# Spreading the bias-table build (parts 1 to 3) over the first pair's matrix products

A Trainium2 kernel in raw Bass, reviewed for correctness before it was run.

## The reference

~~~python
import numpy as np
import jax
import jax.numpy as jnp
def _softmax(x, axis=-1):
    return jax.nn.softmax(x, axis=axis)
def _gelu(x):
    return jax.nn.gelu(x, approximate=True)
def _silu(x):
    return jax.nn.silu(x)
def _sigmoid(x):
    return jax.nn.sigmoid(x)
def _layernorm(x, axis=-1, eps=1e-05):
    m = jnp.mean(x, axis=axis, keepdims=True)
    v = jnp.var(x, axis=axis, keepdims=True)
    return (x - m) / jnp.sqrt(v + eps)
def _scatter_add(tgt, idx, src, axis=0):
    return tgt.at[idx].add(src)
def _segment_sum(src, seg, n):
    return jax.ops.segment_sum(src, seg, n)
kernel_name = 'mk_adaln_ffn_d1_seqx_r4_fa0594'
def setup_inputs(seed: int=0):
    np.random.seed(seed)
    _w = jnp.asarray
    def _rec_inputs():
        import jax
        import jax.numpy as jnp
        _rk = jax.random.key(seed)
        x = -0.000125 + 0.9999 * jax.random.normal(jax.random.fold_in(_rk, 1), (32, 64, 1024), jnp.float32)
        _lenS = 64 - jax.random.randint(jax.random.fold_in(_rk, 7), (32,), 0, max(1, 64 // 4) + 1, jnp.int32)
        _lenS2 = 64 - jax.random.randint(jax.random.fold_in(_rk, 8), (32,), 0, max(1, 64 // 4) + 1, jnp.int32)
        cond_128 = 0.0061147 + 1.02565 * jax.random.normal(jax.random.fold_in(_rk, 11), (32, 128), jnp.float32)
        return (x, cond_128)
    x, cond_128 = _rec_inputs()
    def _L0_cond_setup():
        import jax, jax.numpy as jnp
        import numpy as np
        K = 8
        T = 1.0
        D_EMBD = 128
        IN_C = 64
        OUT_C = 64
        BS = 32
        H = 1024
        HID = 128
        key = jax.random.key(seed)
        ks = jax.random.split(key, 10)
        s = lambda fan_in: 1.0 / np.sqrt(fan_in)
        return {'x': jax.random.normal(ks[0], (BS, IN_C, H), dtype=jnp.float32), 'embedding': jax.random.normal(ks[1], (BS, D_EMBD), dtype=jnp.float32), 'W0': jax.random.normal(ks[2], (D_EMBD, HID), dtype=jnp.float32) * s(D_EMBD), 'b0': jnp.zeros((HID,), dtype=jnp.float32), 'W1': jax.random.normal(ks[3], (HID, HID), dtype=jnp.float32) * s(HID), 'b1': jnp.zeros((HID,), dtype=jnp.float32), 'W2': jax.random.normal(ks[4], (HID, K), dtype=jnp.float32) * s(HID), 'b2': jnp.zeros((K,), dtype=jnp.float32), 'weight': jax.random.normal(ks[5], (K, OUT_C, IN_C, 1), dtype=jnp.float32) * s(IN_C), 'bias_k': jax.random.normal(ks[6], (K, OUT_C), dtype=jnp.float32) * 0.1}
    _L0_cond_all = _L0_cond_setup()
    _L0_cond_in = {k: v for k, v in _L0_cond_all.items() if k in ('W0', 'b0', 'W1', 'b1', 'W2', 'b2', 'weight', 'bias_k')}
    del _L0_cond_all
    def _L0_ffn_setup():
        import jax, jax.numpy as jnp
        import numpy as np
        E = 8
        R = 8
        DIN = 1024
        DOUT = 1024
        TOP_K = 2
        SCALING = 2.0
        def _moe_lora(xf, gate_W, A, B):
            gate_probs = jax.nn.softmax(xf @ gate_W.T, axis=-1)
            weights, sel = jax.lax.top_k(gate_probs, TOP_K)
            weights = weights / jnp.sum(weights, axis=-1, keepdims=True)
            T = xf.shape[0]
            w_dense = jnp.zeros((T, E), xf.dtype).at[jnp.arange(T)[:, None], sel].add(weights)
            h = jnp.einsum('td,erd->ter', xf, A)
            h = h * (w_dense[:, :, None] * SCALING)
            return jnp.einsum('ter,eor->to', h, B)
        key = jax.random.key(seed)
        k0, k1, k2, k3, k4 = jax.random.split(key, 5)
        x = jax.random.normal(k0, (4, 512, DIN), jnp.float32)
        W_base = jax.random.normal(k1, (DOUT, DIN), jnp.float32) * 0.02
        gate_W = jax.random.normal(k2, (E, DIN), jnp.float32) * 0.02
        A = jax.random.normal(k3, (E, R, DIN), jnp.float32) * 0.02
        B = jax.random.normal(k4, (E, DOUT, R), jnp.float32) * 0.02
        return {'x': x, 'W_base': W_base, 'gate_W': gate_W, 'A': A, 'B': B}
    _L0_ffn_all = _L0_ffn_setup()
    _L0_ffn_in = {k: v for k, v in _L0_ffn_all.items() if k in ('W_base', 'gate_W', 'A', 'B')}
    del _L0_ffn_all
    return {'x': x, 'cond_128': cond_128, 'L0_cond_W0': _L0_cond_in['W0'], 'L0_cond_b0': _L0_cond_in['b0'], 'L0_cond_W1': _L0_cond_in['W1'], 'L0_cond_b1': _L0_cond_in['b1'], 'L0_cond_W2': _L0_cond_in['W2'], 'L0_cond_b2': _L0_cond_in['b2'], 'L0_cond_weight': _L0_cond_in['weight'], 'L0_cond_bias_k': _L0_cond_in['bias_k'], 'L0_ffn_W_base': _L0_ffn_in['W_base'], 'L0_ffn_gate_W': _L0_ffn_in['gate_W'], 'L0_ffn_A': _L0_ffn_in['A'], 'L0_ffn_B': _L0_ffn_in['B']}
def reference(x, cond_128, L0_cond_W0, L0_cond_b0, L0_cond_W1, L0_cond_b1, L0_cond_W2, L0_cond_b2, L0_cond_weight, L0_cond_bias_k, L0_ffn_W_base, L0_ffn_gate_W, L0_ffn_A, L0_ffn_B):
    import jax
    import jax.numpy as jnp
    def _L0_cond_ref(x, embedding, W0, b0, W1, b1, W2, b2, weight, bias_k):
        import jax, jax.numpy as jnp
        import numpy as np
        K = 8
        T = 1.0
        D_EMBD = 128
        IN_C = 64
        OUT_C = 64
        BS = 32
        H = 1024
        HID = 128
        h = jax.nn.gelu(embedding @ W0 + b0, approximate=False)
        h = jax.nn.gelu(h @ W1 + b1, approximate=False)
        att = jax.nn.softmax((h @ W2 + b2) / T, axis=-1)
        agg_w = jnp.einsum('bk,koi->boi', att, weight[..., 0])
        agg_b = att @ bias_k
        out = jnp.einsum('boi,bih->boh', agg_w, x) + agg_b[:, :, None]
        return out
    def _L0_ffn_ref(x, W_base, gate_W, A, B):
        import jax, jax.numpy as jnp
        import numpy as np
        E = 8
        R = 8
        DIN = 1024
        DOUT = 1024
        TOP_K = 2
        SCALING = 2.0
        def _moe_lora(xf, gate_W, A, B):
            gate_probs = jax.nn.softmax(xf @ gate_W.T, axis=-1)
            weights, sel = jax.lax.top_k(gate_probs, TOP_K)
            weights = weights / jnp.sum(weights, axis=-1, keepdims=True)
            T = xf.shape[0]
            w_dense = jnp.zeros((T, E), xf.dtype).at[jnp.arange(T)[:, None], sel].add(weights)
            h = jnp.einsum('td,erd->ter', xf, A)
            h = h * (w_dense[:, :, None] * SCALING)
            return jnp.einsum('ter,eor->to', h, B)
        xf = x.reshape(-1, x.shape[-1])
        out = xf @ W_base.T + _moe_lora(xf, gate_W, A, B)
        return out.reshape(*x.shape[:-1], DOUT)
    x = x + _L0_ffn_ref(_L0_cond_ref(x, cond_128, L0_cond_W0, L0_cond_b0, L0_cond_W1, L0_cond_b1, L0_cond_W2, L0_cond_b2, L0_cond_weight, L0_cond_bias_k), L0_ffn_W_base, L0_ffn_gate_W, L0_ffn_A, L0_ffn_B)
    return x
_drawn_inputs = setup_inputs
def setup_inputs(seed=0):
    import zlib
    import numpy as np
    out = dict(_drawn_inputs(seed))
    spreads = {'L0_cond_b0': (0.0, 0.722), 'L0_cond_b1': (0.0, 0.458), 'L0_cond_b2': (0.0, 0.415)}
    factors = {'L0_ffn_gate_W': 3.503, 'L0_ffn_A': 3.034, 'L0_ffn_B': 3.038}
    for name, (base, spread) in spreads.items():
        noise = np.random.default_rng([zlib.crc32(name.encode()), seed]).standard_normal(out[name].shape)
        drawn = base * np.exp(spread * noise) if base else spread * noise
        out[name] = jnp.asarray(drawn.astype(out[name].dtype))
    for name, factor in factors.items():
        out[name] = (out[name] * factor).astype(out[name].dtype)
    return out
~~~

## The kernel before

This version passed the check below.

Parts that the change does not touch are left out, as marked.

~~~python
import concourse.bass as bass
from concourse import mybir
from contextlib import ExitStack
F32 = mybir.dt.float32
F32R = mybir.dt.float32r
U32 = mybir.dt.uint32
I32 = mybir.dt.int32
ACT = mybir.ActivationFunctionType
ALU = mybir.AluOpType
AX = mybir.AxisListType
P = 128
BATCH, CH, D = 32, 64, 1024
TOK = BATCH * CH
TILES = TOK // P
PAIRS = TILES // 2
KC = D // P
HALF = D // 2
HC = KC // 2
K = 8
E, R = 8, 8
ER = E * R
SCALING = 2.0
HID = 128
GZ = E + ER
GW = 2 * GZ
OG = P // K // 2
NG = CH // OG
REP = P // K
AGG_BANK = 2
BLK = HC * HALF
PIECE = BLK // 2
C_EMB, C_W0, C_W1, C_W2 = 0, 32, 160, 288
C_B0, C_B1, C_B2 = 296, 297, 298
C_MLP = 306
C_BK = 306
C_WL = C_BK + CH
C_ALL = C_WL + NG * P
BT = 512
BIAS_PARTS = TOK // BT
B21, B11, B12, B22 = range(4)
W_BLOCKS = [(1, 0), (0, 0), (0, 1), (1, 1)]
G_LOW, G_HIGH, G_DIFF = range(3)
SLOT_A12, SLOT_A11, SLOT_A21, SLOT_A22 = 0, 1, 2, 3
SLOT_S1, SLOT_S2, SLOT_S4, SLOT_S3 = 2, 0, 1, 2
GATE_STEPS = 17
UNITS = 2 * TILES
def build(nc, x, wq, gq, bt, small, out):
    x_t = x.rearrange("b c h -> (b c) h").rearrange("(t p) h -> t p h", p=P)
    out_t = out.rearrange("b c h -> (b c) h").rearrange("(t p) h -> t p h", p=P)
    with ExitStack() as ctx:
        def sb(name, shape, dt=F32):
            return ctx.enter_context(nc.sbuf_tensor(name, shape, dt))
        def ps(name):
            return ctx.enter_context(nc.psum_tensor(name, [P, 512], F32))
        def sem(name):
            return ctx.enter_context(nc.semaphore(name))
# ... lines 57 to 120 left out
        lora_t = sb("lora_t", [P, 2, P], F32R)
        x_ps, y2_ps, z_ps, w_ps = ps("x_ps"), ps("y2_ps"), ps("z_ps"), ps("w_ps")
        y_ps = [ps(f"y_ps{h}") for h in range(2)]
        g_ps = ps("g_ps")
        t_ps = ps("t_ps")
        agg_ps = [z_ps, x_ps, w_ps, y2_ps]
        mlp_loaded = sem("mlp_loaded")
        par_loaded = sem("par_loaded")
# ... lines 129 to 140 left out
        mlp_g = sem("mlp_g")
        att_step = sem("att_step")
        att_exped = sem("att_exped")
        att_mm = sem("att_mm")
        diag_ready = sem("diag_ready")
        bias_in_ready = sem("bias_in_ready")
        bias_mm = sem("bias_mm")
        bias_ready = sem("bias_ready")
        agg_mm = sem("agg_mm")
        agg_ready = sem("agg_ready")
# ... lines 151 to 323 left out
        def _(act):
# ... lines 325 to 342 left out
                                         agg[rows, bass.ds(2 * p + i, 1), :].rearrange("p t c -> p (t c)"),
                                         ACT.Copy).then_inc(blk_hi_ready, 1)
            def y_high(slot, p, n, free=None):
                if free is not None:
                    act.wait_ge(prod_done, free)
                act.wait_ge(y_ready, 4 * p + n + 1)
                nc.scalar.activation(op_hi[:, slot, :], y32[:, n // 2, unit_half(n), :],
                                     ACT.Copy).then_inc(op_hi_ready, 1)
            def s_high(slot, src, ready, free):
                act.wait_ge(prod_done, free)
                act.wait_ge(s_ready, ready)
                nc.scalar.activation(op_hi[:, slot, :], src, ACT.Copy).then_inc(op_hi_ready, 1)
            def ratio_exp(p):
                for i in range(2):
                    act.wait_ge(gate_step, GATE_STEPS * p + 4 + i)
                    nc.scalar.activation(ratio[:, i, :], top[:, i, 0:1], ACT.Exp, bias=top[:, i, 1:2],
                                         scale=-1.0).then_inc(ratio_ready, 1)
            def lora_copy(p, first=False):
                act.wait_ge(lora_t_mm, p + 1)
                if not first:
                    act.wait_ge(lora_done, 4 * p)
                nc.scalar.activation(lora_t[:, :, :].rearrange("p i c -> p (i c)"), t_ps[:, 0:2 * P],
                                     ACT.Copy).then_inc(lora_t_ready, 1)
            def bias_copy(n, bank):
                act.wait_ge(bias_mm, n + 1)
                nc.scalar.activation(bias[:, n * BT:(n + 1) * BT], bank[:, 0:BT], ACT.Copy).then_inc(bias_ready, 1)
            def step(p, more=True, first=False):
                base = first_prod(p)
                if more:
                    x_high(p + 1, 1)
                    block_high(p + 1, 1)
                y_high(SLOT_A22, p, 2, base)
                s_high(SLOT_S1, s12[:, 0, :], 4 * (p - 1) + 1, base)
                if first:
                    act.wait_ge(t_step, 16)
                    t_high(t2_hi, t2)
                s_high(SLOT_S2, s12[:, 1, :], 4 * (p - 1) + 2, base + 1)
                s_high(SLOT_S4, y32[:, 0, 1, :], 4 * (p - 1) + 4, base + 2)
                if more:
                    x_high(p + 1, 2)
                s_high(SLOT_S3, y32[:, 1, 0, :], 4 * (p - 1) + 3, base + 3)
                ratio_exp(p)
                if more:
                    x_high(p + 1, 3)
                    y_high(SLOT_A12, p + 1, 0, base + 5)
                    if more is True:
                        block_high(p + 2, 0)
                        x_high(p + 2, 0)
                    y_high(SLOT_A11, p + 1, 1, base + 6)
                lora_copy(p)
            nc.scalar.preload_act_table(ACT.Gelu)
            act.wait_ge(mlp_loaded, 16)
            for layer, at in ((0, C_B0), (1, C_B1)):
                act.wait_ge(mlp_mm, layer + 1)
                nc.scalar.activation(act_g[:, layer, :], t_ps[:, BATCH * layer:BATCH * (layer + 1)], ACT.Gelu,
                                     bias=par[:, at:at + 1]).then_inc(mlp_g, 1)
            nc.scalar.preload_act_table(ACT.Exp)
            act.wait_ge(att_step, 1)
            nc.scalar.activation(att_exp[:, :], t_ps[0:BATCH, 64:64 + K], ACT.Exp, bias=att_max[:, 0:1],
                                 accum_out=att_sum[:, 0:1]).then_inc(att_exped, 1)
            x_high(0, 0, first=True)
            x_high(0, 1, first=True)
            act.wait_ge(g_loaded, 16)
            for i in range(2):
                nc.scalar.activation(g_w[:, i, :, 0:GZ], g_raw[:, HC * i:HC * (i + 1), :],
                                     ACT.Copy).then_inc(g_hi_ready, 1)
            for g in range(NG // AGG_BANK):
                act.wait_ge(agg_mm, g + 1)
                n = AGG_BANK * OG
                src = agg_ps[g][:, 0:n * TILES].rearrange("p (o t) -> p t o", o=n)
                nc.scalar.activation(agg[:, :, n * g:n * (g + 1)], src, ACT.Copy).then_inc(agg_ready, 1)
            act.wait_ge(zeros_ready, 2)
            act.wait_ge(agg_ready, NG // AGG_BANK)
            block_high(0, 0, first=True)
            bias_copy(0, g_ps)
            block_high(0, 1, first=True)
            w_high(B21, 0)
            w_high(B21, 1)
            bias_copy(1, w_ps)
            y_high(SLOT_A12, 0, 0)
            y_high(SLOT_A11, 0, 1)
            bias_copy(2, y2_ps)
            bias_copy(3, t_ps)
            w_high(B11, 0)
            w_high(B11, 1)
            x_high(0, 2)
            x_high(0, 3)
            w_high(B12, 0)
            w_high(B12, 1)
            w_high(B22, 0)
            w_high(B22, 1)
            act.wait_ge(g_diff_ready, 1)
            nc.scalar.activation(g_w[:, G_DIFF, :, 0:GZ], g_diff[:, :, :], ACT.Copy).then_inc(g_hi_ready, 1)
            act.wait_ge(consts, 8)
            nc.scalar.activation(ident_r[:, :], ident[:, :], ACT.Copy).then_inc(ident_ready, 1)
            y_high(SLOT_A22, 0, 2)
            y_high(SLOT_A21, 0, 3)
            block_high(1, 0)
            x_high(1, 0)
            act.wait_ge(bt_loaded, 32)
            nc.scalar.activation(b_hi[:, :], b_raw[:, :], ACT.Copy).then_inc(b_hi_ready, 1)
            x_high(1, 1)
            block_high(1, 1)
            act.wait_ge(t_step, 4)
            act.wait_ge(g_lo_ready, 3)
            t_high(t1_hi, t1)
            x_high(1, 2)
            ratio_exp(0)
            act.wait_ge(t_step, 12)
            act.wait_ge(t_lo_ready, 2)
            t_high(t3_hi, t3)
            y_high(SLOT_A12, 1, 0, 4)
            x_high(1, 3)
            y_high(SLOT_A11, 1, 1, 4)
            act.wait_ge(t_step, 16)
            act.wait_ge(prod_done, 7)
            t_high(t4_hi, t4)
            block_high(2, 0)
            x_high(2, 0)
            lora_copy(0, first=True)
            step(1, first=True)
            with act.Fori(2, PAIRS - 2) as p:
                step(p)
            step(PAIRS - 2, more=1)
            step(PAIRS - 1, more=False)
        @block.vector
        def _(dve):
            def w_low(b, n):
                dve.wait_ge(w_hi_ready, 2 * b + n + 1)
                nc.vector.tensor_tensor(piece(w_lo[b], n), piece(w_raw[b], n), piece(w_hi[b], n).bitcast(F32),
                                        ALU.subtract).then_inc(w_lo_ready, 1)
            def t_low(dst, src, high, before):
                for n in range(2):
                    dve.wait_ge(t_hi_ready, before + n + 1)
                    nc.vector.tensor_tensor(piece(dst, n), piece(src, n), piece(high, n).bitcast(F32),
                                            ALU.subtract).then_inc(t_lo_ready, 1)
            def block_low(p, i):
                dve.wait_ge(blk_hi_ready, 4 * p + 2 * i + 2)
                for s in range(2):
                    rows = slice(CH * s, CH * (s + 1))
                    nc.vector.tensor_tensor(blk_lo[rows, i, rows],
                                            agg[rows, bass.ds(2 * p + i, 1), :].rearrange("p t c -> p (t c)"),
                                            blk_hi[rows, i, rows].bitcast(F32),
                                            ALU.subtract).then_inc(blk_lo_ready, 1)
            def y_bias(p, n):
                i, h = n // 2, unit_half(n)
                dve.wait_ge(y_mm, 4 * p + n + 1)
                cols = bass.ds((2 * p + i) * P, P)
                nc.vector.tensor_tensor(y32[:, i, h, :].rearrange("p (k c) -> p k c", c=P),
                                        y_ps[h][:, :].rearrange("p (k c) -> p k c", c=P),
                                        bias[:, None, cols].to_broadcast([P, HC, P]),
                                        ALU.add).then_inc(y_ready, 1)
            def op_low(slot, src, ready):
                dve.wait_ge(op_hi_ready, ready)
                nc.vector.tensor_tensor(op_lo[:, slot, :], src, op_hi[:, slot, :].bitcast(F32),
                                        ALU.subtract).then_inc(op_lo_ready, 1)
            def y_low(slot, n, ready):
                op_low(slot, y32[:, n // 2, unit_half(n), :], ready)
            def add_to(parity, i, h, bank):
                cols = x_nat[:, parity, i, half(h)]
                nc.vector.tensor_tensor(cols, bank[:, :], cols, ALU.add).then_inc(evac, 1)
            def gating(p, first=False):
                base = GATE_STEPS * p
                g_v = g_ps[:, 0:2 * GW].rearrange("p (i c) -> p i c", i=2)
                nc.vector.tensor_copy(zg[:, :, :], g_v[:, :, GZ:GW]).then_inc(gate_step, 1)
                dve.wait_ge(gate_step, base + 1)
                nc.vector.tensor_tensor(zg[:, :, 0:E], zg[:, :, 0:E], g_v[:, :, 0:E], ALU.add).then_inc(gate_step, 1)
                dve.wait_ge(gate_step, base + 2)
                nc.vector.tensor_tensor(zg[:, 0, E:GZ], zg[:, 0, E:GZ], g_v[:, 0, E:GZ],
                                        ALU.add).then_inc(gate_step, 1)
                for i in range(2):
                    nc.vector.max(top[:, i, :], zg[:, i, 0:E]).then_inc(gate_step, 1)
                dve.wait_ge(gate_step, base + 5)
                nc.vector.tensor_tensor(zg[:, 1, E:GZ], zg[:, 1, E:GZ], g_v[:, 1, E:GZ],
                                        ALU.add).then_inc(gate_step, 1)
                for i in range(2):
                    nc.vector.max_index(top_at[:, i, :], top[:, i, :], zg[:, i, 0:E]).then_inc(gate_step, 1)
                dve.wait_ge(ratio_ready, 2 * (p + 1))
# ... lines 521 to 550 left out
            def step(p, parity, j, more=True, first=False):
# ... lines 552 to 566 left out
                                        ALU.subtract).then_inc(s_ready, 1)
                op_low(SLOT_S1, s12[:, 0, :], op + 2)
                nc.vector.tensor_tensor(y32[:, 1, 0, :], y32[:, 0, 0, :], y32[:, 1, 0, :],
                                        ALU.subtract).then_inc(s_ready, 1)
                dve.wait_ge(s_ready, s + 2)
                nc.vector.tensor_tensor(y32[:, 0, 1, :], y32[:, 0, 1, :], s12[:, 1, :],
                                        ALU.subtract).then_inc(s_ready, 1)
                if more:
                    block_low(p + 1, 1)
                op_low(SLOT_S2, s12[:, 1, :], op + 3)
                dve.wait_ge(prod_done, prod + 2)
                dve.wait_ge(xn_loaded[parity], 32 * (j + 1))
                add_to(parity, 0, 0, x_ps)
                op_low(SLOT_S4, y32[:, 0, 1, :], op + 4)
                if first:
                    t_low(t2_lo, t2, t2_hi, 6)
                dve.wait_ge(prod_done, prod + 3)
                add_to(parity, 1, 1, y2_ps)
                op_low(SLOT_S3, y32[:, 1, 0, :], op + 5)
                if more:
                    dve.wait_ge(op_lo_ready, op + 4)
                    y_bias(p + 1, 0)
                dve.wait_ge(prod_done, prod + 4)
                gating(p)
                if more:
                    y_bias(p + 1, 1)
                dve.wait_ge(prod_done, prod + 5)
                add_to(parity, 0, 1, x_ps)
                if more:
                    y_low(SLOT_A12, 0, op + 6)
                    if more is True:
                        block_low(p + 2, 0)
                    y_low(SLOT_A11, 1, op + 7)
                dve.wait_ge(lora_done, 4 * p + 1)
                dve.wait_ge(evac, ev + 1)
                add_to(parity, 0, 0, z_ps)
                dve.wait_ge(lora_done, 4 * p + 2)
                dve.wait_ge(evac, ev + 3)
                add_to(parity, 0, 1, y2_ps)
                dve.wait_ge(lora_done, 4 * p + 3)
                add_to(parity, 1, 0, w_ps)
            dve.wait_ge(mlp_mm, 3)
            nc.vector.tensor_reduce(att_max[:, 0:1], t_ps[0:BATCH, 64:64 + K], AX.X, ALU.max,
                                    negate=True).then_inc(att_step, 1)
            dve.wait_ge(att_exped, 1)
            nc.vector.reciprocal(att_inv[:, :], att_sum[:, :]).then_inc(att_step, 1)
            dve.wait_ge(att_step, 2)
            nc.vector.tensor_scalar(att_rep[:, :, :], att_exp[:, None, :].to_broadcast([BATCH, REP, K]),
                                    att_inv[:, 0:1], None, ALU.mult).then_inc(att_step, 1)
            dve.wait_ge(att_mm, 1)
            nc.vector.tensor_copy(att_t[:, :], t_ps[:, 96:96 + BATCH]).then_inc(att_step, 1)
            dve.wait_ge(att_step, 4)
            dve.wait_ge(consts, 7)
            for s in range(2):
                rows = slice(CH * s, CH * (s + 1))
                att_s = att_t[rows, :].rearrange("p (t s) -> p t s", s=2)[:, :, s]
                nc.vector.tensor_tensor(att_diag[rows, :, :],
                                        group_mask[rows, OG * s:OG * (s + 1), None].to_broadcast([CH, OG, TILES]),
                                        att_s[:, None, :].to_broadcast([CH, OG, TILES]),
                                        ALU.mult).then_inc(diag_ready, 1)
            def bias_product(n):
                per = BATCH // BIAS_PARTS
                if n >= 2:
                    dve.wait_ge(bias_mm, n - 1)
                nc.vector.tensor_tensor(bias_in[:, n % 2, :].rearrange("k (b c) -> k b c", c=CH),
                                        att_t[0:K, n * per:(n + 1) * per, None].to_broadcast([K, per, CH]),
                                        par[0:K, None, C_BK:C_BK + CH].to_broadcast([K, per, CH]),
                                        ALU.mult).then_inc(bias_in_ready, 1)
            dve.wait_ge(par_loaded, 16)
            bias_product(0)
            bias_product(1)
            dve.wait_ge(g_hi_ready, 2)
            for i in range(2):
                nc.vector.tensor_tensor(g_w[:, i, :, GZ:GW], g_raw[:, HC * i:HC * (i + 1), :],
                                        g_w[:, i, :, 0:GZ].bitcast(F32), ALU.subtract).then_inc(g_lo_ready, 1)
            block_low(0, 0)
            block_low(0, 1)
            bias_product(2)
            bias_product(3)
            dve.wait_ge(bias_ready, 1)
            w_low(B21, 0)
            y_bias(0, 0)
            y_low(SLOT_A12, 0, 1)
            y_bias(0, 1)
            w_low(B21, 1)
            y_low(SLOT_A11, 1, 2)
            for n in range(2):
                w_low(B11, n)
            nc.vector.tensor_tensor(g_diff[:, :, :], g_raw[:, HC:KC, :], g_raw[:, 0:HC, :],
                                    ALU.subtract).then_inc(g_diff_ready, 1)
            for b in (B12, B22):
                for n in range(2):
                    w_low(b, n)
            y_bias(0, 2)
            y_low(SLOT_A22, 2, 3)
            y_bias(0, 3)
            y_low(SLOT_A21, 3, 4)
            dve.wait_ge(g_hi_ready, 3)
            nc.vector.tensor_tensor(g_w[:, G_DIFF, :, GZ:GW], g_diff[:, :, :], g_w[:, G_DIFF, :, 0:GZ].bitcast(F32),
                                    ALU.subtract).then_inc(g_lo_ready, 1)
            block_low(1, 0)
            dve.wait_ge(b_hi_ready, 1)
            nc.vector.tensor_tensor(b_lo[:, :], b_raw[:, :], b_hi[:, :].bitcast(F32),
                                    ALU.subtract).then_inc(b_lo_ready, 1)
            block_low(1, 1)
            t_low(t1_lo, t1, t1_hi, 0)
            dve.wait_ge(bias_ready, BIAS_PARTS)
            y_bias(1, 0)
            dve.wait_ge(expert_ready, 1)
            dve.wait_ge(prod_done, 6)
            gating(0, first=True)
            y_bias(1, 1)
            t_low(t3_lo, t3, t3_hi, 2)
            y_low(SLOT_A12, 0, 5)
            y_low(SLOT_A11, 1, 6)
            t_low(t4_lo, t4, t4_hi, 4)
            block_low(2, 0)
            dve.wait_ge(xn_loaded[0], 32)
            for n, (i, h, bank) in enumerate(((0, 0, z_ps), (0, 1, x_ps), (1, 0, w_ps), (1, 1, y2_ps))):
                dve.wait_ge(lora_done, n + 1)
                add_to(0, i, h, bank)
            step(1, 1, 0, first=True)
            with dve.Fori(1, PAIRS // 2 - 1) as j:
                step(2 * j, 0, j)
                step(2 * j + 1, 1, j)
            step(PAIRS - 2, 0, PAIRS // 2 - 1, more=1)
            step(PAIRS - 1, 1, PAIRS // 2 - 1, more=False)
            dve.wait_ge(prod_done, first_prod(PAIRS))
            dve.wait_ge(evac, first_evac(PAIRS) - 2)
            add_to(1, 1, 0, x_ps)
            dve.wait_ge(lora_done, 4 * PAIRS)
            add_to(1, 1, 1, x_ps)
        @block.tensor
        def _(pe):
            def gate_small(i, g, slot, k, low, start=False):
                cols = slice(k * P, (k + 1) * P)
                if low:
                    nc.tensor.matmul(g_ps[:, i * GW:i * GW + GZ], op_lo[:, slot, cols], g_w[:, g, k, 0:GZ],
                                     start=False, stop=False, skip_group_check=True)
                else:
                    nc.tensor.matmul(g_ps[:, i * GW:(i + 1) * GW], op_hi[:, slot, cols], g_w[:, g, k, :],
                                     start=start, stop=False, skip_group_check=True)
            def y_small(p, at):
                n, c, which = at // 12, at % 12 // 3, at % 3
                i, h = n // 2, unit_half(n)
                cols = slice(c * P, (c + 1) * P)
                if at % 12 == 0:
                    pe.wait_ge(x_lo_ready, 4 * p + n + 1)
                    if n % 2 == 0:
                        pe.wait_ge(blk_lo_ready, 4 * p + 2 * i + 2)
                    if not (isinstance(p, int) and 4 * p + n < 2):
                        pe.wait_ge(y_ready, 4 * p + n - 1)
                src = x_lo if which == 2 else x_hi
                by = blk_lo if which == 1 else blk_hi
                mm = nc.tensor.matmul(y_ps[h][:, cols], src[:, h, cols], by[:, i, :], start=(which == 0),
                                      stop=(which == 2), skip_group_check=True)
                if at % 12 == 11:
                    mm.then_inc(y_mm, 1)
            def product(dst, slot, high, low, start, between, by_piece=None):
                for k in range(HC):
                    cols = slice(k * P, (k + 1) * P)
                    w = slice(k * HALF, (k + 1) * HALF)
                    if by_piece is not None and k % 2 == 0:
                        pe.wait_ge(w_lo_ready, by_piece + k // 2 + 1)
                    nc.tensor.matmul(dst[:, :], op_hi[:, slot, cols], high[:, w], start=(start and k == 0),
                                     stop=False, skip_group_check=True)
                    between(3 * k)
                    nc.tensor.matmul(dst[:, :], op_hi[:, slot, cols], low[:, w], start=False, stop=False,
                                     skip_group_check=True)
                    between(3 * k + 1)
                    mm = nc.tensor.matmul(dst[:, :], op_lo[:, slot, cols], high[:, w], start=False, stop=False,
                                          skip_group_check=True)
                    if k == HC - 1:
                        mm.then_inc(prod_done, 1)
                    between(3 * k + 2)
            def lora_half(i, h, bank, between):
                nc.tensor.matmul(bank[:, :], lora_t[:, i, :], b_hi[:, half(h)], start=False, stop=False,
                                 skip_group_check=True)
                between(0)
                nc.tensor.matmul(bank[:, :], lora_t[:, i, :], b_lo[:, half(h)], start=False, stop=False,
                                 skip_group_check=True).then_inc(lora_done, 1)
                between(1)
            def transpose_lora(p, i):
                if i == 0:
                    pe.wait_ge(gate_step, GATE_STEPS * (p + 1))
                    if not isinstance(p, int):
                        pe.wait_ge(lora_t_ready, p)
                    elif p > 0:
                        pe.wait_ge(lora_t_ready, p)
                mm = nc.tensor.matmul(t_ps[:, i * P:(i + 1) * P],
                                      lora_split[:, i, :, :].rearrange("p a c -> p (a c)"), ident_r[:, :],
                                      start=True, stop=True, skip_group_check=True)
                if i == 1:
                    mm.then_inc(lora_t_mm, 1)
            def none(at):
                pass
            def step(p, more=True, first=False):
                prod, ev, op = first_prod(p), first_evac(p), first_op(p)
                def gates_and_y(i, g, slot, y_from, start):
                    def between(at):
# ... lines 767 to 791 left out
                pe.wait_ge(op_lo_ready, op + 2)
                if first:
                    pe.wait_ge(t_lo_ready, 2)
                product(y2_ps, SLOT_S1, t1_hi, t1_lo, True, gates_and_y(1, G_LOW, SLOT_S1, 8, True))
                if first:
                    pe.wait_ge(t_lo_ready, 6)
                    pe.wait_ge(g_lo_ready, 3)
                product(w_ps, SLOT_A22, t4_hi, t4_lo, True, gates_and_y(1, G_DIFF, SLOT_A22, 12, False))
                pe.wait_ge(op_lo_ready, op + 3)
                pe.wait_ge(evac, ev + 1)
                if first:
                    pe.wait_ge(t_lo_ready, 8)
                product(x_ps, SLOT_S2, t2_hi, t2_lo, False, only_y(16))
                pe.wait_ge(op_lo_ready, op + 4)
                pe.wait_ge(evac, ev + 2)
                def between_p3(at):
                    if at < 10:
                        only_y(28)(at)
                    else:
                        transpose_lora(p, at - 10)
                product(y2_ps, SLOT_S4, w_hi[B22], w_lo[B22], False, between_p3)
                pe.wait_ge(op_lo_ready, op + 5)
                pe.wait_ge(evac, ev + 3)
                def between_p7(at):
                    if at < 10:
                        only_y(38)(at)
                    if at == 4:
                        pe.wait_ge(lora_t_ready, p + 1)
                        lora_half(0, 0, z_ps, none)
                    if at == 6:
                        lora_half(0, 1, y2_ps, none)
                    if at == 8:
                        lora_half(1, 0, w_ps, none)
                product(x_ps, SLOT_S3, t3_hi, t3_lo, False, between_p7)
            def warm(n):
                for _ in range(n):
                    nc.tensor.matmul(y_ps[0][:, :], ones_r[:, :], ones_r[:, None, :].to_broadcast([P, 4, P]),
                                     start=True, stop=True)
            def bias_group(n, bank):
                pe.wait_ge(bias_in_ready, n + 1)
                nc.tensor.matmul(bank[:, 0:BT], ones[:, :], bias_in[:, n % 2, :],
                                 start=True, stop=True).then_inc(bias_mm, 1)
            pe.wait_ge(ones_ready, 1)
            warm(5)
            pe.wait_ge(mlp_loaded, 16)
            nc.tensor.matmul(t_ps[:, 0:BATCH], par[:, C_W0:C_W0 + HID], par[:, C_EMB:C_EMB + BATCH],
                             start=True, stop=True).then_inc(mlp_mm, 1)
            warm(1)
            pe.wait_ge(mlp_g, 1)
            nc.tensor.matmul(t_ps[:, BATCH:2 * BATCH], par[:, C_W1:C_W1 + HID], act_g[:, 0, :],
                             start=True, stop=True).then_inc(mlp_mm, 1)
            warm(2)
            pe.wait_ge(mlp_g, 2)
            pe.wait_ge(consts, 1)
            nc.tensor.matmul(t_ps[0:BATCH, 64:64 + K], act_g[:, 1, :], par[:, C_W2:C_W2 + K],
                             start=True, stop=False)
            nc.tensor.matmul(t_ps[0:BATCH, 64:64 + K], ones[0:1, 0:BATCH], par[0:1, C_B2:C_B2 + K],
                             start=False, stop=True).then_inc(mlp_mm, 1)
            warm(2)
            pe.wait_ge(att_step, 3)
            pe.wait_ge(consts, 5)
            nc.tensor.matmul(t_ps[:, 96:96 + BATCH], att_rep[:, :, :].rearrange("b o k -> b (o k)"),
                             ident32[:, :], start=True, stop=True).then_inc(att_mm, 1)
            warm(2)
            pe.wait_ge(par_loaded, 16)
            pe.wait_ge(diag_ready, 2)
            for g in range(NG):
                bank = agg_ps[g // AGG_BANK]
                at = g % AGG_BANK * OG * TILES
                mm = nc.tensor.matmul(bank[:, at:at + OG * TILES], par[:, C_WL + P * g:C_WL + P * (g + 1)],
                                      att_diag[:, :, :].rearrange("p o t -> p (o t)"), start=True, stop=True)
                if g % AGG_BANK == AGG_BANK - 1:
                    mm.then_inc(agg_mm, 1)
            bias_group(0, g_ps)
            warm(2)
            for at in range(24):
                y_small(0, at)
            pe.wait_ge(agg_ready, NG // AGG_BANK)
            bias_group(1, w_ps)
            bias_group(2, y2_ps)
            pe.wait_ge(att_step, 4)
            bias_group(3, t_ps)
            pe.wait_ge(op_lo_ready, 1)
            pe.wait_ge(g_lo_ready, 2)
            pe.wait_ge(bias_ready, 1)
            def between_q0(at):
                if at % 3 < 2:
                    gate_small(0, G_HIGH, SLOT_A12, at // 3, low=(at % 3 == 1), start=(at == 0))
                else:
                    y_small(0, 24 + at // 3)
            def between_q1(at):
                if at % 3 < 2:
                    gate_small(0, G_LOW, SLOT_A11, at // 3, low=(at % 3 == 1))
                else:
                    y_small(0, 28 + at // 3)
            def between_q3(at):
                if at < 4:
                    y_small(0, 44 + at)
                else:
                    y_small(1, at - 4)
            def between_q4(at):
                if at % 3 < 2:
                    gate_small(1, G_LOW, SLOT_A21, at // 3, low=(at % 3 == 1), start=(at == 0))
                else:
                    y_small(1, 8 + at // 3)
            def between_q5(at):
                if at % 3 < 2:
                    gate_small(1, G_HIGH, SLOT_A22, at // 3, low=(at % 3 == 1))
                else:
                    y_small(1, 12 + at // 3)
            def between_q7(at):
                if at < 10:
                    y_small(1, 28 + at)
                else:
                    transpose_lora(0, at - 10)
            product(z_ps, SLOT_A12, w_hi[B21], w_lo[B21], True, between_q0, by_piece=0)
            pe.wait_ge(op_lo_ready, 2)
            product(z_ps, SLOT_A11, w_hi[B11], w_lo[B11], False, between_q1, by_piece=2)
            product(x_ps, SLOT_A11, w_hi[B12], w_lo[B12], True, lambda at: y_small(0, 32 + at), by_piece=4)
            product(x_ps, SLOT_A12, w_hi[B22], w_lo[B22], False, between_q3, by_piece=6)
            pe.wait_ge(op_lo_ready, 4)
            pe.wait_ge(bias_ready, 4)
            product(w_ps, SLOT_A21, w_hi[B11], w_lo[B11], True, between_q4)
            product(w_ps, SLOT_A22, w_hi[B21], w_lo[B21], False, between_q5)
            product(y2_ps, SLOT_A21, w_hi[B12], w_lo[B12], True, lambda at: y_small(1, 16 + at))
            pe.wait_ge(ident_ready, 1)
            product(y2_ps, SLOT_A22, w_hi[B22], w_lo[B22], False, between_q7)
            pe.wait_ge(lora_t_ready, 1)
            pe.wait_ge(b_lo_ready, 1)
            for n, (i, h, bank) in enumerate(((0, 0, z_ps), (0, 1, x_ps), (1, 0, w_ps), (1, 1, y2_ps))):
                lora_half(i, h, bank, lambda at: y_small(1, 38 + 2 * n + at))
            y_small(1, 46)
            y_small(1, 47)
            step(1, first=True)
            with pe.Fori(2, PAIRS - 2) as p:
                step(p)
            step(PAIRS - 2)
            step(PAIRS - 1, more=False)
            pe.wait_ge(evac, first_evac(PAIRS) - 1)
            lora_half(1, 1, x_ps, none)
def kernel(**inputs):
    import numpy as np
    import concourse.bacc as bacc
    from concourse import mybir as mb
    from concourse.bass_utils import run_bass_kernel_spmd
    a = {k: np.asarray(v) for k, v in inputs.items()}
    wt = a["L0_ffn_W_base"].T.reshape(2, HC, P, 2, HALF).transpose(2, 0, 3, 1, 4).reshape(P, 2, 2, BLK)
    wq = np.stack([wt[:, i, j] for i, j in W_BLOCKS], axis=1).reshape(P, 4 * BLK)
    gq = np.concatenate([a["L0_ffn_gate_W"], a["L0_ffn_A"].reshape(ER, D)], axis=0).T
    gq = gq.reshape(KC, P, GZ).transpose(1, 0, 2).reshape(P, KC * GZ)
    bt = a["L0_ffn_B"].transpose(0, 2, 1).reshape(ER, D)
    small = np.zeros((P, C_ALL), np.float32)
    small[:, C_EMB:C_EMB + BATCH] = a["cond_128"].T
    small[:, C_W0:C_W0 + HID] = a["L0_cond_W0"]
    small[:, C_W1:C_W1 + HID] = a["L0_cond_W1"]
    small[:, C_W2:C_W2 + K] = a["L0_cond_W2"]
    small[:, C_B0] = a["L0_cond_b0"]
    small[:, C_B1] = a["L0_cond_b1"]
    small[0, C_B2:C_B2 + K] = a["L0_cond_b2"]
    small[0:K, C_BK:C_BK + CH] = a["L0_cond_bias_k"]
    wl = a["L0_cond_weight"].reshape(K, NG, OG, CH).transpose(2, 0, 1, 3).reshape(CH, NG, CH)
    for s in range(2):
        view = small[CH * s:CH * (s + 1), C_WL:C_ALL]
        for g in range(NG):
            view[:, P * g + CH * s:P * g + CH * (s + 1)] = wl[:, g]
    nc = bacc.Bacc("TRN2", target_bir_lowering=False, num_devices=1)
    arrays = {"x_in": a["x"], "wq_in": wq, "gq_in": gq, "bt_in": bt, "small_in": small}
    arrays = {k: np.ascontiguousarray(v) for k, v in arrays.items()}
    aps = [nc.dram_tensor(k, v.shape, mb.dt.from_np(v.dtype), kind="ExternalInput").ap() for k, v in arrays.items()]
    out = nc.dram_tensor("out_0", (BATCH, CH, D), mb.dt.float32, kind="ExternalOutput").ap()
    build(nc, *aps, out)
    r = run_bass_kernel_spmd(nc, [arrays], core_ids=[0])
    return r.results[0]["out_0"]
~~~

## The change

The per-token bias table is built in four parts of 512 columns, and only part 0 is needed by pairs 0 and 1. The change takes the PE products and ACT copies of parts 1, 2 and 3 out of the start-up path and puts them between the first pair's large products, in banks that are still idle. The last `bias_product` moves later on DVE, the PE waits on `bias_ready` are split per bank, and DVE waits for the whole table only before `step(1)`. The first large product can then start earlier with the arithmetic unchanged.

~~~diff
--- before.py
+++ after.py
@@ -417,29 +417,29 @@
             bias_copy(0, g_ps)
             block_high(0, 1, first=True)
             w_high(B21, 0)
             w_high(B21, 1)
-            bias_copy(1, w_ps)
             y_high(SLOT_A12, 0, 0)
             y_high(SLOT_A11, 0, 1)
-            bias_copy(2, y2_ps)
-            bias_copy(3, t_ps)
             w_high(B11, 0)
             w_high(B11, 1)
             x_high(0, 2)
             x_high(0, 3)
             w_high(B12, 0)
             w_high(B12, 1)
             w_high(B22, 0)
             w_high(B22, 1)
+            bias_copy(1, w_ps)
             act.wait_ge(g_diff_ready, 1)
             nc.scalar.activation(g_w[:, G_DIFF, :, 0:GZ], g_diff[:, :, :], ACT.Copy).then_inc(g_hi_ready, 1)
             act.wait_ge(consts, 8)
             nc.scalar.activation(ident_r[:, :], ident[:, :], ACT.Copy).then_inc(ident_ready, 1)
+            bias_copy(2, y2_ps)
             y_high(SLOT_A22, 0, 2)
             y_high(SLOT_A21, 0, 3)
             block_high(1, 0)
             x_high(1, 0)
+            bias_copy(3, t_ps)
             act.wait_ge(bt_loaded, 32)
             nc.scalar.activation(b_hi[:, :], b_raw[:, :], ACT.Copy).then_inc(b_hi_ready, 1)
             x_high(1, 1)
             block_high(1, 1)
@@ -641,9 +641,8 @@
                                         g_w[:, i, :, 0:GZ].bitcast(F32), ALU.subtract).then_inc(g_lo_ready, 1)
             block_low(0, 0)
             block_low(0, 1)
             bias_product(2)
-            bias_product(3)
             dve.wait_ge(bias_ready, 1)
             w_low(B21, 0)
             y_bias(0, 0)
             y_low(SLOT_A12, 0, 1)
@@ -656,8 +655,9 @@
                                     ALU.subtract).then_inc(g_diff_ready, 1)
             for b in (B12, B22):
                 for n in range(2):
                     w_low(b, n)
+            bias_product(3)
             y_bias(0, 2)
             y_low(SLOT_A22, 2, 3)
             y_bias(0, 3)
             y_low(SLOT_A21, 3, 4)
@@ -669,9 +669,8 @@
             nc.vector.tensor_tensor(b_lo[:, :], b_raw[:, :], b_hi[:, :].bitcast(F32),
                                     ALU.subtract).then_inc(b_lo_ready, 1)
             block_low(1, 1)
             t_low(t1_lo, t1, t1_hi, 0)
-            dve.wait_ge(bias_ready, BIAS_PARTS)
             y_bias(1, 0)
             dve.wait_ge(expert_ready, 1)
             dve.wait_ge(prod_done, 6)
             gating(0, first=True)
@@ -684,8 +683,9 @@
             dve.wait_ge(xn_loaded[0], 32)
             for n, (i, h, bank) in enumerate(((0, 0, z_ps), (0, 1, x_ps), (1, 0, w_ps), (1, 1, y2_ps))):
                 dve.wait_ge(lora_done, n + 1)
                 add_to(0, i, h, bank)
+            dve.wait_ge(bias_ready, BIAS_PARTS)
             step(1, 1, 0, first=True)
             with dve.Fori(1, PAIRS // 2 - 1) as j:
                 step(2 * j, 0, j)
                 step(2 * j + 1, 1, j)
@@ -866,12 +866,8 @@
             warm(2)
             for at in range(24):
                 y_small(0, at)
             pe.wait_ge(agg_ready, NG // AGG_BANK)
-            bias_group(1, w_ps)
-            bias_group(2, y2_ps)
-            pe.wait_ge(att_step, 4)
-            bias_group(3, t_ps)
             pe.wait_ge(op_lo_ready, 1)
             pe.wait_ge(g_lo_ready, 2)
             pe.wait_ge(bias_ready, 1)
             def between_q0(at):
@@ -906,16 +902,22 @@
                     transpose_lora(0, at - 10)
             product(z_ps, SLOT_A12, w_hi[B21], w_lo[B21], True, between_q0, by_piece=0)
             pe.wait_ge(op_lo_ready, 2)
             product(z_ps, SLOT_A11, w_hi[B11], w_lo[B11], False, between_q1, by_piece=2)
+            bias_group(1, w_ps)
             product(x_ps, SLOT_A11, w_hi[B12], w_lo[B12], True, lambda at: y_small(0, 32 + at), by_piece=4)
+            bias_group(2, y2_ps)
             product(x_ps, SLOT_A12, w_hi[B22], w_lo[B22], False, between_q3, by_piece=6)
+            pe.wait_ge(att_step, 4)
+            bias_group(3, t_ps)
             pe.wait_ge(op_lo_ready, 4)
-            pe.wait_ge(bias_ready, 4)
+            pe.wait_ge(bias_ready, 2)
             product(w_ps, SLOT_A21, w_hi[B11], w_lo[B11], True, between_q4)
             product(w_ps, SLOT_A22, w_hi[B21], w_lo[B21], False, between_q5)
+            pe.wait_ge(bias_ready, 3)
             product(y2_ps, SLOT_A21, w_hi[B12], w_lo[B12], True, lambda at: y_small(1, 16 + at))
             pe.wait_ge(ident_ready, 1)
+            pe.wait_ge(bias_ready, 4)
             product(y2_ps, SLOT_A22, w_hi[B22], w_lo[B22], False, between_q7)
             pe.wait_ge(lora_t_ready, 1)
             pe.wait_ge(b_lo_ready, 1)
             for n, (i, h, bank) in enumerate(((0, 0, z_ps), (0, 1, x_ps), (1, 0, w_ps), (1, 1, y2_ps))):
~~~

## The check

The check is the build for the chip, then a run in the instruction-level simulator with its race detector on. The run must end, and the outputs must be finite and agree with the reference within bounds. The ways it can end:

A. it passes
B. a data race: two accesses to the same memory (SBUF, PSUM or DRAM) that nothing orders, a PSUM bank conflict among them
C. a semaphore race: a wait that different increments can meet, or an increment or clear that is not ordered with a wait and can change what the wait sees
D. deadlock or hang: instructions wait on each other for ever, whether the build finds the cycle, the simulator stops, or the run times out
E. NaN or inf turns up in an output or on the way
F. wrong values: finite, but they differ from the reference by more than the check allows
G. a read of memory that was never written or still holds another tile's data, or an access out of bounds
H. the build refuses the kernel: no space, an operand or instruction that the hardware rules do not allow, or a check of the builder such as low-precision accumulation
I. the chip stops the program with an error

## The review, before the run

Q0 to Q7 below are the eight products of pair 0 in PE order.

**Deadlock, the first risk, since three engines are reordered.**
- `bias_group(1, w_ps)` follows Q1. It needs `bias_in_ready` 2, which DVE gives early. Q0 and Q1 need `w_lo_ready` up to 4, `op_lo_ready` 2 and `x_lo_ready` 3. ACT's `w_high(B11)` and `x_high(0, 2)` now come before any late `bias_copy`.
- `bias_product(3)` waits for `bias_mm` 2, given by `bias_group(1)`. DVE reaches it after all eight `w_low`, so Q2 and Q3 have their weights.
- `bias_group(2, y2_ps)` needs `bias_in_ready` 3. `bias_product(2)` waits only for `bias_mm` 1.
- In Q3, `y_small(1, 0)` needs `y_ready` 3, `x_lo_ready` 5 and `blk_lo_ready` 6. `y_bias(0, 2)` follows `bias_product(3)`, whose wait was met before Q2.
- `block_high(1, 0)` and `x_high(1, 0)` follow `bias_copy(1)` and `bias_copy(2)` on ACT. These need `bias_mm` 2 and 3, both issued before Q3. They also follow `y_high(SLOT_A21, 0, 3)`, which needs `y_small(0, 47)`, issued in Q3 at slot 3, before `y_small(1, 0)` at slot 4.
- `bias_copy(3, t_ps)` stands after `x_high(1, 0)`. Before it, the copy would have closed a cycle through Q3. Here Q3 can finish, `bias_group(3)` gives `bias_mm` 4, and ACT goes on to `x_high(1, 1)`, which Q5 needs.
- The PE waits for `bias_ready` 2, 3 and 4 depend on copies whose groups were issued earlier on PE. No cycle was found.

**PSUM banks.**
- `w_ps`: `agg_ready` 4 frees it, `bias_group(1)` writes it, and Q4 overwrites it after `pe.wait_ge(bias_ready, 2)`. Q2 and Q3 use `x_ps` and the y banks.
- `y2_ps`: written after Q2, overwritten by Q6 after `bias_ready` 3.
- `t_ps`: `att_step` 4 still guards the old attention read. The transposes in Q7 come after `bias_ready` 4.
- `g_ps`: part 0 keeps its `bias_ready` 1 wait before Q0.
- The moved matmuls use `start=True, stop=True` in banks with no open group, so they clear no bits of a live sum.

**`bias_in`, two slots.** Part 2 reuses slot 0 after `bias_mm` 1, part 3 reuses slot 1 after `bias_mm` 2. Each write follows the PE read of the earlier part.

**`bias` table.** `y_bias(p, n)` reads columns `(2p+i)*P`. Pairs 0 and 1 end at column 511, inside part 0, which DVE has already waited for. Pair 2 first appears as `y_bias(p + 1, 0)` in `step(1)`, now behind `dve.wait_ge(bias_ready, BIAS_PARTS)`. No unwritten column is read.

**Ordering lost with the old waits.** `y_bias(1, 0)` overwrites `y32`, whose ACT read is covered by DVE's earlier `op_hi_ready` wait in `y_low`. The next A12 and A11 writes to `op_lo` follow `prod_done` 6. PE's operands have their own `op_lo_ready`, `w_lo_ready` and `g_lo_ready` waits.

**Semaphores.** Each of `bias_mm`, `bias_ready` and `bias_in_ready` is raised by one engine in order, four times in total. None of the moved code is inside a loop, and all thresholds lie within 4.

**Numerics, shapes.** The operands, sizes and arithmetic of each part are unchanged.

**Least trusted: storage lifetimes in the omitted declarations.** `par` and `att_t` now live until the late `bias_product(3)`, and `bias_in` until after Q3. The visible sizes suggest that some start-up buffers share space. The waits `act.wait_ge(g_lo_ready, 3)` before `t1_hi` and `prod_done` 7 before `t4_hi` point the same way.

For the visible later writers order survives. `bias_product(3)` still precedes the third `g_lo_ready` on DVE. `t_high(t1_hi, t1)` follows `bias_copy(3)` on ACT, and hence the last PE read of `bias_in`. A GpSimd write or a DMA over that space, released by `w_lo_ready`, would be the exception; nothing shown has it. An omitted DMA wait on late bias progress would likewise be a hang risk.

Chances: A 88%, B 4%, C 1%, D 4%, E 0.5%, F 1%, G 0.5%, H 0.7%, I 0.3%.

Forecast: A.

## The result

The version passed the check. It also gave the right result on a Trainium2 chip.

## An earlier try

An earlier version of this change deadlocked:

~~~text
DeadlockException: Deadlock detected!
simulate(): machine quiescent with 17 timeline(s) still parked — deadlock:
  core 0 I-101: parked on SemWait { wait: SyncWait { sync_type: semaphore, id: 142, ant_name: Some("b_lo_ready"), wait_mode: sem_ge_imm, wait_value: Some(1), wait_reg: None }, receive_overhead_ns: 0 }
  core 0 I-1674: parked on SemWait { wait: SyncWait { sync_type: semaphore, id: 144, ant_name: Some("x_lo_ready"), wait_mode: sem_ge_imm, wait_value: Some(5), wait_reg: None }, receive_overhead_ns: 12 }
  core 0 I-276: parked on SemWait { wait: SyncWait { sync_type: semaphore, id: 143, ant_name: Some("x_hi_ready"), wait_mode: sem_ge_imm, wait_value: Some(5), wait_reg: None }, receive_overhead_ns: 35 }
  core 0 I-279: parked on DeviceAcquire { device: Engine { engine: Pool, component: WAIT_STAGE }, role: OTHER, parts: DeviceParts { mask: 65535, mode: 0 } }
  core 0 I-400: parked on SemWait { wait: SyncWait { sync_type: semaphore, id: 129, ant_name: Some("bias_mm"), wait_mode: sem_ge_imm, wait_value: Some(4), wait_reg: None }, receive_overhead_ns: 8 }
[cut]
~~~

From that version to this one:

~~~diff
--- before.py
+++ after.py
@@ -430,21 +430,21 @@
             w_high(B22, 1)
             bias_copy(1, w_ps)
             act.wait_ge(g_diff_ready, 1)
             nc.scalar.activation(g_w[:, G_DIFF, :, 0:GZ], g_diff[:, :, :], ACT.Copy).then_inc(g_hi_ready, 1)
             act.wait_ge(consts, 8)
             nc.scalar.activation(ident_r[:, :], ident[:, :], ACT.Copy).then_inc(ident_ready, 1)
             bias_copy(2, y2_ps)
             y_high(SLOT_A22, 0, 2)
             y_high(SLOT_A21, 0, 3)
-            bias_copy(3, t_ps)
             block_high(1, 0)
             x_high(1, 0)
+            bias_copy(3, t_ps)
             act.wait_ge(bt_loaded, 32)
             nc.scalar.activation(b_hi[:, :], b_raw[:, :], ACT.Copy).then_inc(b_hi_ready, 1)
             x_high(1, 1)
             block_high(1, 1)
             act.wait_ge(t_step, 4)
             act.wait_ge(g_lo_ready, 3)
             t_high(t1_hi, t1)
             x_high(1, 2)
             ratio_exp(0)
~~~

## Which parts matter

Each of these was run through the same check:

- the change without its part at lines 421 to 425 (from `bias_copy(1, w_ps)`) of the kernel before: deadlocked ("DeadlockException: Deadlock detected! / simulate(): machine quiescent with 26 timeline(s) still parked — deadlock: /   core 0 I-1579: parked on SemWait { wait: SyncWait { sync_type: semaphore, id: 151, ant_name: Some("op_lo_ready"), wait_mode: sem_ge_imm, wait_value: Some(1), wait_reg: None }, receive_overhead_ns: 12 }")
- the change without its part at lines 673 to 688 (from `dve.wait_ge(bias_ready, BIAS_PARTS)`) of the kernel before: passed the check
- the change without its part at lines 870 to 918 (from `bias_group(1, w_ps)`) of the kernel before: passed the check

## Why

Q0 to Q7 are the eight `product` calls of pair 0 in PE order.

**Engine order is the part that failed in the runs shown.** PE now issues `bias_group(1, w_ps)` after Q1, `bias_group(2, y2_ps)` after Q2 and `bias_group(3, t_ps)` after Q3. ACT blocks in each `bias_copy` at `act.wait_ge(bias_mm, n + 1)`. So everything the products up to that group need from ACT must stand before the copy.

- **Copy 1.** Q1 runs with `by_piece=2`, so it needs `w_lo_ready` 4 and with it `w_high(B11, 1)`. `y_small(0, 24)` in Q0 needs `x_lo_ready` 3, which is `x_high(0, 2)`'s share. Both stand before the new `bias_copy(1, w_ps)`.
- **Copy 2.** Q2 needs `w_high(B12, ...)`, which is earlier on ACT.
- **Copy 3.** In Q3, slots 4 to 11 run `y_small(1, at - 4)`. `y_small(1, 0)` waits for `x_lo_ready` 5 and `blk_lo_ready` 6, and so for `x_high(1, 0)` and `block_high(1, 0)`. Both now precede `bias_copy(3, t_ps)`.

**The earlier try decides copy 3.** There ACT had `bias_copy(3, t_ps)` before `block_high(1, 0)` and `x_high(1, 0)`, while PE had Q3 before `bias_group(3, t_ps)`. ACT waited for `bias_mm` 4, which PE gives only after Q3. PE waited inside Q3 for `x_lo_ready` 5, which needs `x_hi_ready` 5 from the `x_high` behind ACT's wait. The dump prints all three: `bias_mm` 4, `x_lo_ready` 5, `x_hi_ready` 5. Moving one line past two broke the cycle. A copy between `block_high(1, 0)` and `x_high(1, 0)` would leave the same cycle (not run).

**The run without the part at lines 421 to 425 decides copy 1.** With the early `bias_copy(1, w_ps)` back before `y_high(SLOT_A12, 0, 0)`, ACT waits for `bias_mm` 2, given after Q1. Before Q0, PE stands at `pe.wait_ge(op_lo_ready, 1)`, and DVE's `y_low(SLOT_A12, 0, 1)` needs the `y_high` behind ACT's wait. The printed waiter on `op_lo_ready` 1 fits.

**The PE move is not needed for correctness.** Without the part at lines 870 to 918 the check passed. Early groups with late copies leave data longer in `w_ps`, `y2_ps` and `t_ps` and hold Q0 behind `bias_group(3, t_ps)`, which needs the later `bias_product(3)`; the old `pe.wait_ge(bias_ready, 4)` stands before Q4. Early copies with late groups deadlocked, so the two moves are not equal here.

**Banks.** Q4 overwrites `w_ps` after `pe.wait_ge(bias_ready, 2)`, Q6 overwrites `y2_ps` after 3, and Q7's transposes overwrite `t_ps` after 4. Dropping one of these would remove the direct order between an ACT read and a PE write (not run). ACT's order also gives an indirect one: `op_lo_ready` 4 depends on `y_high(SLOT_A21, 0, 3)`, which is behind copies 1 and 2. Whether the detector would accept that alone is not settled.

**`bias_in` slots.** Parts 2 and 3 reuse slots 0 and 1 after `dve.wait_ge(bias_mm, n - 1)`, which waits for the product that read the slot.

**Bias table.** `y_bias` on pair 1 reads up to, but not including, column (2·1+1)·128+128 = 512, so it stays inside part 0. `y_bias` on pair 2 first appears in `step(1)`, after `dve.wait_ge(bias_ready, BIAS_PARTS)`. The run with that wait left in its old place also passed, so this move is not needed for a pass.

**Not settled.** No timing is shown, so the gain is unknown. No run removes the `bias_ready` waits one by one. Declarations and the code that makes `x_lo` are left out, so storage sharing is judged only by the pass.

## On a chip

A simulator pass does not by itself prove that real engine timing never puts two engines on one PSUM bank and quadrant at the same time, which the Trainium skill's page "PSUM — Partial Sum Buffer" says raises an error and can corrupt data. The code's `bias_ready` waits order the three reused banks, and the version also gave the right result on a Trainium2 chip, with no count of runs shown.

## The review in hindsight

The forecast was right. The deciding step was the placing of the last copy: "`bias_copy(3, t_ps)` stands after `x_high(1, 0)`. Before it, the copy would have closed a cycle through Q3." The earlier try is exactly that order, and its dump names the semaphores of that cycle. The review also noted that `w_high(B11)` and `x_high(0, 2)` come before any late copy, which is the same kind of check that the first left-out run fails.

The place of least trust was given to storage lifetimes in left-out lines, which no run shown tests apart. The failing runs shown broke on the order of ACT copies, which is visible and falls under what the review called the first risk. The review did not say that the PE and ACT moves are unequal: late groups with early copies hang, while early groups with late copies pass.

## What to carry to other kernels

When a producer is moved later on one in-order engine, list everything that engine must get through first, and check that the consumer's engine issues whatever that work needs from it, directly or through other engines, before it blocks on the producer. Include work interleaved into the products by callbacks: here the `y_small` calls inside Q3 needed the next pair's `x_high`, and one copy two lines too early hung the kernel. Producer and consumer moves were not symmetric here: with the PE groups left early the check passed, while with the ACT copies left early it deadlocked. A late consumer needs its own check too, since the producer's engine later waits for it, here on `bias_ready`.
